# A change to a kernel

A Trainium2 kernel in Tile. Each change is traced through the code before it is run; then its result is given, and at the end why.

## The inputs

The reference program's inputs, by name, type and shape:

~~~text
x: float32 [16, 192, 56, 56]
L0_conv_Wk: float32 [192, 192]
L0_conv_Wv: float32 [192, 192]
L0_conv_Wr: float32 [192, 192]
L0_conv_Wo: float32 [192, 192]
L0_conv_ln_g: float32 [192]
L0_conv_ln_b: float32 [192]
L0_conv_w_decay: float32 [192]
L0_conv_u: float32 [192]
L1_conv_Wk: float32 [192, 192]
L1_conv_Wv: float32 [192, 192]
L1_conv_Wr: float32 [192, 192]
L1_conv_Wo: float32 [192, 192]
L1_conv_ln_g: float32 [192]
L1_conv_ln_b: float32 [192]
L1_conv_w_decay: float32 [192]
L1_conv_u: float32 [192]
L2_conv_Wk: float32 [192, 192]
L2_conv_Wv: float32 [192, 192]
L2_conv_Wr: float32 [192, 192]
L2_conv_Wo: float32 [192, 192]
L2_conv_ln_g: float32 [192]
L2_conv_ln_b: float32 [192]
L2_conv_w_decay: float32 [192]
L2_conv_u: float32 [192]
L3_conv_conv_w: float32 [192, 384]
L3_conv_conv_b: float32 [192]
L3_conv_bn_gamma: float32 [192]
L3_conv_bn_beta: float32 [192]
L3_conv_bn_mean: float32 [192]
L3_conv_bn_var: float32 [192]
~~~

## The kernel

This version passes the check below.

~~~python
from contextlib import ExitStack
import numpy as np
import concourse.bass as bass
import concourse.tile as tile
from concourse import mybir
from concourse._compat import with_exitstack
F32 = mybir.dt.float32
AF = mybir.ActivationFunctionType
ALU = mybir.AluOpType
P = 128
C = 192
H = 56
W = 56
T = H * W
CH = 224
NCH = T // CH
WCOLS = 448
SHIFT = 2 * W
NEG_INF = -1e38
EPS = 1e-5
NLAYERS = 3
TABLES = "natural_log_exp_and_others"
NPAR = 4
GAMMA_, BETA_, DECAY_, U_ = range(4)
CONVB, BNG, BNB, BNM, BNV = range(NPAR * NLAYERS, NPAR * NLAYERS + 5)
NVEC = NPAR * NLAYERS + 5
@with_exitstack
def kernel_body(ctx: ExitStack, tc: tile.TileContext, x, wproj, wconv, wconst, ones, vecs, out):
    nc = tc.nc
    V, S, G, PE = nc.vector, nc.scalar, nc.gpsimd, nc.tensor
    npairs = x.shape[0] // 2
    const = ctx.enter_context(tc.tile_pool(name="const", bufs=1))
    big = ctx.enter_context(tc.tile_pool(name="big", bufs=3))
    work = ctx.enter_context(tc.tile_pool(name="work", bufs=20))
    half = ctx.enter_context(tc.tile_pool(name="half", bufs=4))
    small = ctx.enter_context(tc.tile_pool(name="small", bufs=2))
    psum = ctx.enter_context(tc.tile_pool(name="psum", bufs=3, space=bass.MemoryType.PSUM))
    psvar = ctx.enter_context(tc.tile_pool(name="psvar", bufs=1, space=bass.MemoryType.PSUM))
    AC = slice(0, 3, 2)
    ngen = [0]
    def name(s):
        ngen[0] += 1
        return f"{s}_{ngen[0]}"
    def wtile(s, n=CH):
        return work.tile([P, 3, n], F32, tag="w", name=name(s))
    def pstile(s):
        return psum.tile([P, 3, 256], F32, tag="ps", name=name(s))
    def dram_parts(ap, pr, lo, n):
        b0, b1 = 2 * pr, 2 * pr + 1
        cols = slice(lo, lo + n)
        return [
            (slice(0, P), 0, ap[b0, 0:P, cols]),
            (slice(0, 64), 1, ap[b0, P:C, cols]),
            (slice(64, P), 1, ap[b1, P:C, cols]),
            (slice(0, P), 2, ap[b1, 0:P, cols]),
        ]
    def load_x(pr):
        xt = big.tile([P, 3, T], F32, tag="big", name=name("x"))
        n = T // 2
        for lo in range(0, T, n):
            for rows, j, d in dram_parts(x, pr, lo, n):
                nc.sync.dma_start(xt[rows, j, lo : lo + n], d)
        return xt
    x_cur = load_x(0)
    vec = const.tile([P, NVEC, 2], F32, tag="vec", name="vec")
    nc.scalar.dma_start(vec, vecs)
    gmat = const.tile([P, WCOLS], F32, tag="gmat", name="gmat")
    cmat = const.tile([P, WCOLS], F32, tag="cmat", name="cmat")
    nc.scalar.dma_start(gmat, wconst[0])
    nc.scalar.dma_start(cmat, wconst[1])
    one = const.tile([P, P], F32, tag="one", name="one")
    nc.scalar.dma_start(one, ones)
    wsb = []
    for l in range(NLAYERS):
        ws = []
        for i in range(4):
            w = const.tile([P, WCOLS], F32, tag=f"w{l}_{i}", name=f"w{l}_{i}")
            nc.scalar.dma_start(w, wproj[l, i])
            ws.append(w)
        wsb.append(ws)
    wcx = const.tile([P, WCOLS], F32, tag="wcx", name="wcx")
    wcj = const.tile([P, WCOLS], F32, tag="wcj", name="wcj")
    nc.scalar.dma_start(wcx, wconv[0])
    nc.scalar.dma_start(wcj, wconv[1])
    eps = const.tile([P, 1], F32, tag="eps", name="eps")
    G.memset(eps, EPS)
    def project(ps, terms, n):
        last = len(terms) - 1
        for j in (0, 2):
            rows = slice(0, 64) if j == 0 else slice(64, P)
            for i, (w, r) in enumerate(terms):
                PE.matmul(ps[:, j, :n], w[:, 0:P], r(slice(0, P), j), start=(i == 0), stop=False)
                PE.matmul(ps[:, j, :n], w[rows, C : C + P], r(rows, 1), start=False, stop=(i == last))
            if j == 0:
                for i, (w, r) in enumerate(terms):
                    PE.matmul(ps[:, 1, :n], w[:, C + P : WCOLS], r(slice(0, P), 1), start=(i == 0), stop=False)
                    PE.matmul(ps[0:64, 1, :n], w[:, P:C], r(slice(0, P), 0), start=False, stop=(i == last))
                    PE.matmul(ps[64:P, 1, :n], w[:, P:C], r(slice(0, P), 2), start=False, stop=(i == last))
    def of(t):
        return lambda rows, j: t[rows, j, :]
    def by_channel(fn):
        fn(AC, 0)
        fn(slice(1, 2), 1)
    def layer_params(l):
        b = NPAR * l
        w = const.tile([P, 2], F32, tag=f"dec{l}", name=f"dec{l}")
        nw = const.tile([P, 2], F32, tag=f"ndec{l}", name=f"ndec{l}")
        S.activation(nw, vec[:, b + DECAY_, :], AF.Exp)
        V.tensor_scalar(w, nw, -1.0, None, ALU.mult)
        wo = wsb[l][3]
        bt = small.tile([P, 3, 1], F32, tag="s3", name=name("lnb"))
        V.tensor_copy(bt[:, 0, :], vec[:, b + BETA_, 0:1])
        V.tensor_copy(bt[:, 1, :], vec[:, b + BETA_, 1:2])
        V.tensor_copy(bt[:, 2, :], vec[:, b + BETA_, 0:1])
        ps = pstile("pswob")
        project(ps, [(wo, of(bt))], 1)
        wob = const.tile([P, 2], F32, tag=f"wob{l}", name=f"wob{l}")
        V.tensor_copy(wob[:, 0:1], ps[:, 0, 0:1])
        V.tensor_copy(wob[:, 1:2], ps[:, 1, 0:1])
        V.tensor_scalar(wo[:, 0:C], wo[:, 0:C], vec[:, b + GAMMA_, 0:1], None, ALU.mult)
        V.tensor_scalar(wo[:, C:WCOLS], wo[:, C:WCOLS], vec[:, b + GAMMA_, 1:2], None, ALU.mult)
        return w, nw, vec[:, b + U_, :], wob
    def conv_params():
        inv = const.tile([P, 2], F32, tag="inv", name="inv")
        cb = const.tile([P, 2], F32, tag="cb", name="cb")
        tmp = const.tile([P, 2], F32, tag="cbt", name="cbt")
        S.activation(inv, vec[:, BNV, :], AF.Sqrt, bias=eps)
        V.reciprocal(inv, inv)
        V.tensor_mul(inv, inv, vec[:, BNG, :])
        V.tensor_sub(tmp, vec[:, CONVB, :], vec[:, BNM, :])
        V.tensor_mul(tmp, tmp, inv)
        V.tensor_add(cb, tmp, vec[:, BNB, :])
        return inv, cb
    params = [layer_params(l) for l in range(NLAYERS)]
    conv_inv, conv_bias = conv_params()
    def new_stats():
        return small.tile([P, 3, NCH, 6], F32, tag="stats", name=name("stats"))
    def chunk_stats(stats, xt, c):
        for j in range(3):
            V.bn_stats(stats[:, j, c, :], xt[:, j, c * CH : (c + 1) * CH])
    def group_norm(stats):
        mv = small.tile([P, 3, 2], F32, tag="mv", name=name("mv"))
        for j in range(3):
            V.bn_aggr(mv[:, j, :], stats[:, j, :, :].rearrange("p c s -> p (c s)"))
        ps = pstile("psgm")
        project(ps, [(gmat, lambda rows, j: mv[rows, j, 0:1])], 1)
        nm = small.tile([P, 3, 1], F32, tag="nm", name=name("nm"))
        V.tensor_scalar(nm, ps[:, :, 0:1], -1.0, None, ALU.mult)
        t = small.tile([P, 3, 1], F32, tag="gt", name=name("gt"))
        V.tensor_add(t, mv[:, :, 0:1], nm)
        V.tensor_mul(t, t, t)
        V.tensor_add(t, t, mv[:, :, 1:2])
        ps = pstile("psgv")
        project(ps, [(gmat, of(t))], 1)
        rstd = small.tile([P, 3, 1], F32, tag="rstd", name=name("rstd"))
        tc.keep_in_program_order(S.activation(rstd, ps[:, :, 0:1], AF.Sqrt, bias=eps))
        V.reciprocal(rstd, rstd)
        return nm, rstd
    def normalize(dst, xt, c, nm, rstd):
        for j in range(3):
            G.tensor_scalar(dst[:, j, :], xt[:, j, c * CH : (c + 1) * CH], nm[:, j, :], rstd[:, j, :], ALU.add, ALU.mult)
    class Chunk:
        pass
    def pipeline(chunks, stages):
        todo = []
        for c in chunks:
            s = Chunk()
            s.c, s.cols, s.prev = c, slice(c * CH, (c + 1) * CH), todo[-1] if todo else None
            todo.append(s)
        for step in range(len(todo) + max(lag for _, lag in stages)):
            for stage, lag in stages:
                if 0 <= step - lag < len(todo):
                    stage(todo[step - lag])
    def wkv_stages(prm, k, wv, fwd):
        w, nw, u, _ = prm
        if fwd:
            first, last, before, after = 0, CH, slice(0, CH), slice(1, CH + 1)
            order = slice(None, None, 1)
        else:
            first, last, before, after = CH, 0, slice(1, CH + 1), slice(0, CH)
            order = slice(None, None, -1)
        def scan(s, key, init, data0, data1, op0, op1):
            t = wtile(key, CH + 1)
            if s.prev is None:
                G.memset(t[:, :, first : first + 1], init)
                start = t[:, :, first : first + 1]
            else:
                start = getattr(s.prev, key)[:, :, last : last + 1]
                G.tensor_copy(t[:, :, first : first + 1], start)
            for j in range(3):
                V.tensor_tensor_scan(
                    t[:, j, after][:, order], data0(j), data1[:, j, :][:, order], start[:, j, :], op0, op1
                )
            setattr(s, key, t)
        def weights(s):
            kc = k[:, :, s.cols]
            scan(s, "o", NEG_INF, lambda j: w[:, j % 2 : j % 2 + 1].to_broadcast([P, CH]), kc, ALU.add, ALU.max)
            d = wtile("d")
            V.tensor_sub(d, kc, s.o[:, :, before])
            s.a2, s.b2, s.a, s.bw = wtile("a2"), wtile("b2"), wtile("a"), wtile("bw")
            def clamps(js, i):
                col = slice(i, i + 1)
                S.activation(s.a2[:, js, :], d[:, js, :], AF.Relu, bias=nw[:, col], scale=1.0)
                S.activation(s.b2[:, js, :], d[:, js, :], AF.Relu, bias=w[:, col], scale=-1.0)
                V.tensor_scalar(s.a[:, js, :], d[:, js, :], u[:, col], 0.0, ALU.add, ALU.max)
                V.tensor_scalar(s.bw[:, js, :], d[:, js, :], u[:, col], 0.0, ALU.add, ALU.min)
            by_channel(clamps)
            S.activation(s.a2, s.a2, AF.Exp, scale=-1.0)
            S.activation(s.b2, s.b2, AF.Exp, scale=-1.0)
            S.activation(s.a, s.a, AF.Exp, scale=-1.0)
            S.activation(s.bw, s.bw, AF.Exp)
        def sums(s):
            v_ps = pstile("vps")
            project(v_ps, [(wv, of(s.xn))], CH)
            v = v_ps[:, :, :CH]
            a2 = lambda j: s.a2[:, j, :][:, order]
            scan(s, "q", 0.0, a2, s.b2, ALU.mult, ALU.add)
            s.den = wtile("den")
            G.tensor_mul(s.den, s.a, s.q[:, :, before])
            G.tensor_add(s.den, s.den, s.bw)
            bv = wtile("bv")
            V.tensor_mul(bv, s.b2, v)
            s.num = wtile("num")
            V.tensor_mul(s.num, s.bw, v)
            scan(s, "p", 0.0, a2, bv, ALU.mult, ALU.add)
            V.tensor_mul(s.a, s.a, s.p[:, :, before])
            V.tensor_add(s.num, s.num, s.a)
        def inverse(s):
            s.inv = wtile("inv")
            S.activation(s.inv, s.den, AF.Ln)
            S.activation(s.inv, s.inv, AF.Exp, scale=-1.0)
            G.tensor_mul(s.den, s.den, s.inv)
        def minus_y(s, dst):
            V.tensor_mul(s.num, s.num, s.inv)
            V.scalar_tensor_tensor(dst, s.den, 2.0, s.num, ALU.subtract, ALU.mult)
        return weights, sums, inverse, minus_y
    def wkv_layer(l, xt, stats):
        _, _, _, wob = prm = params[l]
        wk, wv, wr, wo = wsb[l]
        nm, rstd = group_norm(stats)
        tc.keep_in_program_order(S.preload_act_table_set(TABLES))
        k = big.tile([P, 3, T], F32, tag="big", name=name("k"))
        yf = big.tile([P, 3, T], F32, tag="big", name=name("yf"))
        new = new_stats()
        def keys(s):
            s.xn = wtile("xn")
            normalize(s.xn, xt, s.c, nm, rstd)
            kps = pstile("kps")
            project(kps, [(wk, of(s.xn))], CH)
            S.activation(k[:, :, s.cols], kps[:, :, :CH], AF.Copy)
        weights, sums, inverse, minus_y = wkv_stages(prm, k, wv, True)
        def forward_out(s):
            minus_y(s, yf[:, :, s.cols])
        pipeline(
            range(NCH),
            [(keys, 0), (sums, 1), (inverse, 1), (forward_out, 1), (weights, 0)],
        )
        def gate(s):
            s.xn = wtile("xn")
            normalize(s.xn, xt, s.c, nm, rstd)
            rps = pstile("rps")
            project(rps, [(wr, of(s.xn))], CH)
            s.sg = wtile("sg")
            e = wtile("e")
            r = rps[:, :, :CH]
            S.activation(s.sg, r, AF.Relu, scale=-1.0)
            S.activation(e, r, AF.Abs)
            S.activation(e, e, AF.Exp, scale=-1.0)
            S.activation(e, e, AF.Ln, bias=1.0)
            G.tensor_add(s.sg, s.sg, e)
            S.activation(s.sg, s.sg, AF.Exp, scale=-1.0)
        weights, sums, inverse, minus_y = wkv_stages(prm, k, wv, False)
        def mix(s):
            h = s.inv
            minus_y(s, h)
            V.tensor_add(h, h, yf[:, :, s.cols])
            V.scalar_tensor_tensor(h, h, -0.5, s.sg, ALU.mult, ALU.mult)
            cps = pstile("cps")
            project(cps, [(cmat, of(h))], CH)
            s.hc = wtile("hc")
            S.activation(s.hc, cps[:, :, :CH], AF.Copy)
        def variance(s):
            sq = wtile("sq")
            G.tensor_mul(sq, s.hc, s.hc)
            vp = psvar.tile([P, 2, 512], F32, tag="var", name=name("var"))
            for i, rows in ((0, slice(0, 64)), (1, slice(64, P))):
                PE.matmul(vp[:, i, :CH], one, sq[:, 2 * i, :], start=True, stop=False)
                PE.matmul(vp[:, i, :CH], one[rows, :], sq[rows, 1, :], start=False, stop=True)
            ve = half.tile([P, 2, CH], F32, tag="h", name=name("ve"))
            s.rs = rs = half.tile([P, 2, CH], F32, tag="h", name=name("rs"))
            t = half.tile([P, 2, CH], F32, tag="h", name=name("nt"))
            S.activation(ve, vp[:, :, :CH], AF.Identity, bias=eps)
            S.activation(rs, ve, AF.Ln)
            S.activation(rs, rs, AF.Exp, scale=-0.5)
            G.tensor_mul(t, rs, rs)
            G.tensor_mul(t, t, ve)
            G.tensor_scalar(t, t, -0.5, 1.5, ALU.mult, ALU.add)
            G.tensor_mul(rs, rs, t)
        def project_out(s):
            ops = pstile("ops")
            project(ops, [(wo, of(s.hc))], CH)
            y, rs = wtile("y"), s.rs
            V.tensor_mul(y[:, AC, :], ops[:, AC, :CH], rs)
            V.tensor_mul(y[0:64, 1, :], ops[0:64, 1, :CH], rs[0:64, 0, :])
            V.tensor_mul(y[64:P, 1, :], ops[64:P, 1, :CH], rs[64:P, 1, :])
            def residual(js, i):
                V.scalar_tensor_tensor(
                    xt[:, js, s.cols], y[:, js, :], wob[:, i : i + 1], xt[:, js, s.cols], ALU.add, ALU.add
                )
            by_channel(residual)
            chunk_stats(new, xt, s.c)
        pipeline(
            reversed(range(NCH)),
            [(inverse, 1), (gate, 0), (variance, 2), (weights, 0), (sums, 0), (project_out, 2), (mix, 1)],
        )
        return new
    def graph_conv(pr, xt, xn, nm, rstd):
        for c in range(NCH):
            normalize(xn[:, :, c * CH : (c + 1) * CH], xt, c, nm, rstd)
        for c in range(NCH):
            lo = c * CH
            cols = slice(lo, lo + CH)
            m, ml = wtile("m"), wtile("ml")
            cuts = [(0, CH)] if 0 < c < NCH - 1 else [(0, SHIFT), (SHIFT, CH - SHIFT)]
            for off, n in cuts:
                up, dn = (lo + off - SHIFT) % T, (lo + off + SHIFT) % T
                V.tensor_max(m[:, :, off : off + n], xn[:, :, up : up + n], xn[:, :, dn : dn + n])
            xr = xn[:, :, cols].rearrange("p j (r w) -> p j r w", w=W)
            mr = ml.rearrange("p j (r w) -> p j r w", w=W)
            V.tensor_max(mr[:, :, :, 2 : W - 2], xr[:, :, :, 0 : W - 4], xr[:, :, :, 4:W])
            V.tensor_max(mr[:, :, :, 0:2], xr[:, :, :, W - 2 : W], xr[:, :, :, 2:4])
            V.tensor_max(mr[:, :, :, W - 2 : W], xr[:, :, :, W - 4 : W - 2], xr[:, :, :, 0:2])
            V.tensor_max(m, m, ml)
            V.tensor_max(m, m, xn[:, :, cols])
            G.tensor_sub(m, m, xn[:, :, cols])
            ps = pstile("cv")
            project(ps, [(wcx, lambda rows, j: xn[rows, j, cols]), (wcj, of(m))], CH)
            g = wtile("g")
            def gelu(js, i):
                S.activation(
                    g[:, js, :], ps[:, js, :CH], AF.Gelu,
                    bias=conv_bias[:, i : i + 1], scale=conv_inv[:, i : i + 1],
                )
            by_channel(gelu)
            V.tensor_add(xt[:, :, cols], xt[:, :, cols], g)
            if c % 2 == 1:
                for rows, j, dst in dram_parts(out, pr, lo - CH, 2 * CH):
                    nc.sync.dma_start(dst, xt[rows, j, lo - CH : lo + CH])
    for pr in range(npairs):
        xt = x_cur
        stats = new_stats()
        for c in range(NCH):
            chunk_stats(stats, xt, c)
        for l in range(NLAYERS):
            stats = wkv_layer(l, xt, stats)
        nm, rstd = group_norm(stats)
        xn = big.tile([P, 3, T], F32, tag="big", name=name("xn"))
        if pr + 1 < npairs:
            x_cur = load_x(pr + 1)
        graph_conv(pr, xt, xn, nm, rstd)
def _pack(w):
    z = np.zeros((P, WCOLS), w.dtype)
    z[:, 0:C] = w[0:P, :]
    z[0:64, C : C + P] = w[P:C, 0:P]
    z[64:P, C : C + P] = w[P:C, 0:P]
    z[0:64, C + P : C + P + 64] = w[P:C, P:C]
    z[64:P, C + P + 64 : WCOLS] = w[P:C, P:C]
    return z
def _column(v):
    return np.stack([v[0:P], np.concatenate([v[P:C], v[P:C]])], axis=1)
def _lay_out(inputs):
    x = np.asarray(inputs["x"])
    x = x.reshape(x.shape[0], C, T)
    layer = [{k: np.asarray(inputs[f"L{l}_conv_{k}"]) for k in ("Wk", "Wv", "Wr", "Wo", "ln_g", "ln_b", "w_decay", "u")} for l in range(NLAYERS)]
    conv = {k: np.asarray(inputs[f"L3_conv_{k}"]) for k in ("conv_w", "conv_b", "bn_gamma", "bn_beta", "bn_mean", "bn_var")}
    wproj = np.stack([np.stack([_pack(q[k].T) for k in ("Wk", "Wv", "Wr", "Wo")]) for q in layer])
    wconv = np.stack([_pack(conv["conv_w"][:, 0:C].T), _pack(conv["conv_w"][:, C : 2 * C].T)])
    cols = []
    for q in layer:
        cols += [_column(q[k]) for k in ("ln_g", "ln_b", "w_decay", "u")]
    cols += [_column(conv[k]) for k in ("conv_b", "bn_gamma", "bn_beta", "bn_mean", "bn_var")]
    vecs = np.stack(cols, axis=1)
    group = np.kron(np.eye(32), np.full((6, 6), 1.0 / 6)).astype(np.float32)
    centre = (np.eye(C) - 1.0 / C).astype(np.float32)
    wconst = np.stack([_pack(group), _pack(centre)])
    ones = np.full((P, P), 1.0 / C, np.float32)
    return {"x": x, "wproj": wproj, "wconv": wconv, "wconst": wconst, "ones": ones, "vecs": vecs}
def kernel(**inputs):
    import concourse.bacc as _bacc
    from concourse.bass_utils import run_bass_kernel_spmd as _run
    shape = tuple(np.asarray(inputs["x"]).shape)
    nc = _bacc.Bacc("TRN2", target_bir_lowering=False, num_devices=1)
    arrays, args = {}, []
    for key, a in _lay_out(inputs).items():
        a = np.ascontiguousarray(a)
        arrays[f"in_{key}_dram"] = a
        args.append(nc.dram_tensor(f"in_{key}_dram", a.shape, mybir.dt.from_np(a.dtype), kind="ExternalInput").ap())
    args.append(nc.dram_tensor("out_0_dram", (shape[0], C, T), F32, kind="ExternalOutput").ap())
    with tile.TileContext(nc) as tc:
        kernel_body(tc, *args)
    r = _run(nc, [arrays], core_ids=[0])
    return r.results[0]["out_0_dram"].reshape(shape)
~~~

## The check

Each version is built for the chip and then run in the instruction-level simulator with its race detector on. The run must end, and the outputs must be finite and agree with the reference within bounds. A version can fail by a data race, a semaphore race, a deadlock, NaN or inf, wrong values, a read of memory that it has not written, or a refusal by the build. The simulator fills memory that was never written with NaN and refuses most reads of bytes that still belong to an earlier tile. Tile gives a tile its slot at its first write; tiles of one tag take their slots in the order in which the code first writes them, while other ready work may be reordered; a deadlock over slots is found when the kernel is built.

## Change 1, to the kernel above

~~~diff
--- before.py
+++ after.py
@@ -5,6 +5,7 @@
 from concourse import mybir
 from concourse._compat import with_exitstack
 F32 = mybir.dt.float32
+I32 = mybir.dt.int32
 AF = mybir.ActivationFunctionType
 ALU = mybir.AluOpType
 P = 128
@@ -20,12 +21,19 @@
 EPS = 1e-5
 NLAYERS = 3
 TABLES = "natural_log_exp_and_others"
+L = 448
+NL = T // L
+FCOLS = 640
+SUM_MAX = 1e15
+EDGE_MIN = 1e-16
+UW_MIN, UW_MAX = -4.0, 16.0
+MEAN_MAX = 16.0
 NPAR = 4
 GAMMA_, BETA_, DECAY_, U_ = range(4)
 CONVB, BNG, BNB, BNM, BNV = range(NPAR * NLAYERS, NPAR * NLAYERS + 5)
 NVEC = NPAR * NLAYERS + 5
 @with_exitstack
-def kernel_body(ctx: ExitStack, tc: tile.TileContext, x, wproj, wconv, wconst, ones, vecs, out):
+def general_path(ctx: ExitStack, tc: tile.TileContext, x, wproj, wconv, wconst, ones, vecs, out):
     nc = tc.nc
     V, S, G, PE = nc.vector, nc.scalar, nc.gpsimd, nc.tensor
     npairs = x.shape[0] // 2
@@ -358,6 +366,421 @@
         if pr + 1 < npairs:
             x_cur = load_x(pr + 1)
         graph_conv(pr, xt, xn, nm, rstd)
+@with_exitstack
+def fast_path(ctx: ExitStack, tc: tile.TileContext, flag, x, wproj, wfold, wcfold, wconst, sums, picks, vecs, out):
+    nc = tc.nc
+    V, S, G, PE = nc.vector, nc.scalar, nc.gpsimd, nc.tensor
+    npairs = x.shape[0] // 2
+    const = ctx.enter_context(tc.tile_pool(name="fconst", bufs=1))
+    wpool = ctx.enter_context(tc.tile_pool(name="fweights", bufs=1))
+    keep = ctx.enter_context(tc.tile_pool(name="fkeep", bufs=1))
+    work = ctx.enter_context(tc.tile_pool(name="fwork", bufs=6))
+    row = ctx.enter_context(tc.tile_pool(name="frow", bufs=2))
+    small = ctx.enter_context(tc.tile_pool(name="fsmall", bufs=2))
+    psum = ctx.enter_context(tc.tile_pool(name="fpsum", bufs=8, space=bass.MemoryType.PSUM))
+    AC = slice(0, 3, 2)
+    LO, HI = slice(0, 64), slice(64, P)
+    ngen = [0]
+    def name(s):
+        ngen[0] += 1
+        return f"{s}_{ngen[0]}"
+    def wtile(s):
+        return work.tile([P, 3, L], F32, tag="w", name=name(s))
+    def bank(s):
+        return psum.tile([P, 512], F32, tag="ps", name=name(s))
+    def stile(s, n=1):
+        return small.tile([P, 3, n], F32, tag=s, name=name(s))
+    def by_channel(fn):
+        fn(AC, 0)
+        fn(slice(1, 2), 1)
+    def column(j):
+        return slice(j % 2, j % 2 + 1)
+    def load_x(pr):
+        tiles = []
+        b0, b1 = 2 * pr, 2 * pr + 1
+        for c in range(NL):
+            t = keep.tile([P, 3, L + 1], F32, tag=f"s{pr % 2}c{c}", name=name("x"))
+            cols = slice(c * L, (c + 1) * L)
+            nc.sync.dma_start(t[:, 0, 0:L], x[b0, 0:P, cols])
+            nc.sync.dma_start(t[LO, 1, 0:L], x[b0, P:C, cols])
+            nc.sync.dma_start(t[HI, 1, 0:L], x[b1, P:C, cols])
+            nc.sync.dma_start(t[:, 2, 0:L], x[b1, 0:P, cols])
+            tiles.append(t)
+        return tiles
+    x_next = load_x(0)
+    vec = const.tile([P, NVEC, 2], F32, tag="vec", name="fvec")
+    nc.scalar.dma_start(vec, vecs)
+    gmat = const.tile([P, WCOLS], F32, tag="gmat", name="fgmat")
+    nc.scalar.dma_start(gmat, wconst[0])
+    ones = const.tile([P, 3, 32], F32, tag="sums", name="fsums")
+    nc.scalar.dma_start(ones, sums)
+    pick = const.tile([P, 3, P], F32, tag="picks", name="fpicks")
+    nc.scalar.dma_start(pick, picks)
+    wos = []
+    for l in range(NLAYERS):
+        w = const.tile([P, WCOLS], F32, tag=f"wo{l}", name=f"fwo{l}")
+        nc.scalar.dma_start(w, wproj[l, 3])
+        wos.append(w)
+    eps = const.tile([P, 1], F32, tag="eps", name="feps")
+    G.memset(eps, EPS)
+    eps4 = const.tile([P, 1], F32, tag="eps4", name="feps4")
+    G.memset(eps4, 4 * EPS)
+    def load_weights(l):
+        kv = wpool.tile([P, 2, FCOLS], F32, tag="kv", name=name("wkv"))
+        nc.scalar.dma_start(kv, wfold[l, :, 0:2, :])
+        r = wpool.tile([P, 1, FCOLS], F32, tag="r", name=name("wr"))
+        nc.scalar.dma_start(r, wfold[l, :, 2:3, :])
+        return kv, r
+    def packed(w):
+        return lambda j, k: {
+            (0, 0): w[:, 0:P], (2, 0): w[:, 0:P],
+            (0, 1): w[LO, C : C + P], (2, 1): w[HI, C : C + P],
+            (1, 1): w[:, C + P : WCOLS], (1, 0): w[:, P:C], (1, 2): w[:, P:C],
+        }[j, k]
+    def folded(w):
+        return lambda j, k: {
+            (0, 0): w[:, 0:P], (2, 0): w[:, C : C + P],
+            (0, 1): w[LO, 2 * C : 2 * C + P], (2, 1): w[HI, 2 * C : 2 * C + P],
+            (1, 1): w[:, 2 * C + P : FCOLS], (1, 0): w[:, P:C], (1, 2): w[:, C + P : 2 * C],
+        }[j, k]
+    def project(ps, terms, n):
+        last = len(terms) - 1
+        for i, (w, r) in enumerate(terms):
+            PE.matmul(ps[0][:, :n], w(0, 0), r(slice(0, P), 0), start=(i == 0), stop=False)
+            PE.matmul(ps[2][:, :n], w(2, 0), r(slice(0, P), 2), start=(i == 0), stop=False)
+            PE.matmul(ps[0][:, :n], w(0, 1), r(LO, 1), start=False, stop=(i == last))
+            PE.matmul(ps[2][:, :n], w(2, 1), r(HI, 1), start=False, stop=(i == last))
+        project_rest(ps[1], terms, n)
+    def project_rest(ps, terms, n):
+        last = len(terms) - 1
+        for i, (w, r) in enumerate(terms):
+            PE.matmul(ps[:, :n], w(1, 1), r(slice(0, P), 1), start=(i == 0), stop=False)
+            PE.matmul(ps[LO, :n], w(1, 0), r(slice(0, P), 0), start=False, stop=(i == last))
+            PE.matmul(ps[HI, :n], w(1, 2), r(slice(0, P), 2), start=False, stop=(i == last))
+    def project_small(ps, w, r, n):
+        for j, rows in ((0, LO), (2, HI)):
+            PE.matmul(ps[:, j * n : j * n + n], w(j, 0), r(slice(0, P), j), start=True, stop=False)
+            PE.matmul(ps[:, j * n : j * n + n], w(j, 1), r(rows, 1), start=False, stop=True)
+        project_rest(ps[:, n : 2 * n], [(w, r)], n)
+    def banks(s):
+        return [bank(s) for _ in range(3)]
+    def of(t):
+        return lambda rows, j: t[rows, j, :]
+    NOK = 2 * 3 * NL + 3
+    ok = const.tile([P, NOK], F32, tag="ok", name="fok")
+    G.memset(ok, 1.0)
+    def require(cols, value, limit, op):
+        t = small.tile([P, cols.stop - cols.start], F32, tag=f"t{cols.stop - cols.start}", name=name("req"))
+        V.tensor_scalar(t, value, limit, None, op)
+        V.tensor_tensor(ok[:, cols], ok[:, cols], t, ALU.min)
+    def layer_params(l):
+        b = NPAR * l
+        dec = const.tile([P, 2], F32, tag=f"dec{l}", name=f"fdec{l}")
+        cc = const.tile([P, 2], F32, tag=f"cc{l}", name=f"fcc{l}")
+        edge = const.tile([P, 2], F32, tag=f"edge{l}", name=f"fedge{l}")
+        w = small.tile([P, 2], F32, tag="p2", name=name("w"))
+        S.activation(w, vec[:, b + DECAY_, :], AF.Exp)
+        S.activation(dec, w, AF.Exp, scale=-1.0)
+        S.activation(edge, w, AF.Exp, scale=-float(T))
+        uw = small.tile([P, 2], F32, tag="p2", name=name("uw"))
+        V.tensor_sub(uw, vec[:, b + U_, :], w)
+        require(slice(0, 2), uw, UW_MIN, ALU.is_ge)
+        require(slice(0, 2), uw, UW_MAX, ALU.is_le)
+        S.activation(cc, uw, AF.Exp)
+        V.tensor_scalar(cc, cc, -1.0, None, ALU.add)
+        wo = wos[l]
+        bt = stile("lnb")
+        for j in range(3):
+            V.tensor_copy(bt[:, j, :], vec[:, b + BETA_, column(j)])
+        ps = banks("pswob")
+        project(ps, [(packed(wo), of(bt))], 1)
+        wob = const.tile([P, 2], F32, tag=f"wob{l}", name=f"fwob{l}")
+        V.tensor_copy(wob[:, 0:1], ps[0][:, 0:1])
+        V.tensor_copy(wob[:, 1:2], ps[1][:, 0:1])
+        V.tensor_scalar(wo[:, 0:C], wo[:, 0:C], vec[:, b + GAMMA_, 0:1], None, ALU.mult)
+        V.tensor_scalar(wo[:, C:WCOLS], wo[:, C:WCOLS], vec[:, b + GAMMA_, 1:2], None, ALU.mult)
+        rest = small.tile([P, C], F32, tag="rest", name=name("rest"))
+        V.tensor_copy(rest[:, 0:P], wo[:, C : C + P])
+        V.tensor_copy(rest[LO, P:C], wo[LO, C + P : C + P + 64])
+        V.tensor_copy(rest[HI, P:C], wo[HI, C + P + 64 : WCOLS])
+        ps = banks("psctr")
+        project(ps, [(packed(cmat), lambda rows, j: rest[rows, :] if j == 1 else wo[rows, 0:C])], C)
+        V.tensor_copy(wo[:, 0:C], ps[0][:, 0:C])
+        V.tensor_copy(wo[:, C : C + P], ps[1][:, 0:P])
+        V.tensor_copy(wo[LO, C + P : C + P + 64], ps[1][LO, P:C])
+        V.tensor_copy(wo[HI, C + P + 64 : WCOLS], ps[1][HI, P:C])
+        return dec, cc, edge, wob, packed(wo)
+    def conv_params():
+        inv = const.tile([P, 2], F32, tag="inv", name="finv")
+        cb = const.tile([P, 2], F32, tag="cb", name="fcb")
+        tmp = const.tile([P, 2], F32, tag="cbt", name="fcbt")
+        S.activation(inv, vec[:, BNV, :], AF.Sqrt, bias=eps)
+        V.reciprocal(inv, inv)
+        V.tensor_mul(inv, inv, vec[:, BNG, :])
+        V.tensor_sub(tmp, vec[:, CONVB, :], vec[:, BNM, :])
+        V.tensor_mul(tmp, tmp, inv)
+        V.tensor_add(cb, tmp, vec[:, BNB, :])
+        return inv, cb
+    conv_inv, conv_bias = conv_params()
+    cmat = work.tile([P, 3, L], F32, tag="w", name="fcmat")[:, 0, :]
+    nc.scalar.dma_start(cmat, wconst[1])
+    params = [layer_params(l) for l in range(NLAYERS)]
+    def new_stats():
+        return small.tile([P, 3, NL, 6], F32, tag="stats", name=name("stats"))
+    def chunk_stats(stats, xs, c):
+        for j in range(3):
+            V.bn_stats(stats[:, j, c, :], xs[c][:, j, 0:L])
+    def group_norm(stats, xs, at):
+        mv = stile("mv", 2)
+        for j in range(3):
+            V.bn_aggr(mv[:, j, :], stats[:, j, :, :].rearrange("p c s -> p (c s)"))
+        t = stile("gt")
+        V.tensor_mul(t, mv[:, :, 0:1], mv[:, :, 0:1])
+        V.tensor_add(mv[:, :, 1:2], mv[:, :, 1:2], t)
+        ps = bank("psg")
+        project_small(ps, packed(gmat), of(mv), 2)
+        m = ps[:, 0:6].rearrange("p (j s) -> p j s", s=2)
+        nm = stile("nm")
+        V.tensor_scalar(nm, m[:, :, 0:1], -1.0, None, ALU.mult)
+        m2 = stile("m2")
+        V.tensor_mul(m2, nm, nm)
+        var = stile("var")
+        V.scalar_tensor_tensor(var, m2, -1.0, m[:, :, 1:2], ALU.mult, ALU.add)
+        V.tensor_scalar(var, var, EPS, None, ALU.add)
+        rstd = stile("rstd")
+        tc.keep_in_program_order(S.activation(rstd, var, AF.Ln))
+        tc.keep_in_program_order(S.activation(rstd, rstd, AF.Exp, scale=-0.5))
+        for c in at:
+            G.tensor_copy(xs[c][:, :, L : L + 1], nm)
+        V.tensor_mul(t, rstd, rstd)
+        V.tensor_mul(t, t, var)
+        V.tensor_scalar(t, t, -0.5, 1.5, ALU.mult, ALU.add)
+        V.tensor_mul(rstd, rstd, t)
+        V.scalar_tensor_tensor(var, var, MEAN_MAX, m2, ALU.mult, ALU.is_ge)
+        last = slice(2 * 3 * NL, 2 * 3 * NL + 3)
+        V.tensor_tensor(ok[:, last], ok[:, last], var[:, :, 0], ALU.min)
+        return rstd
+    def fold(eng, w, rstd):
+        eng.tensor_scalar(w[:, :, 0:C], w[:, :, 0:C], rstd[:, 0, :], None, ALU.mult)
+        eng.tensor_scalar(w[:, :, C : 2 * C], w[:, :, C : 2 * C], rstd[:, 2, :], None, ALU.mult)
+        eng.tensor_scalar(w[:, :, 2 * C : FCOLS], w[:, :, 2 * C : FCOLS], rstd[:, 1, :], None, ALU.mult)
+    def bias_column(ps, tag):
+        b = stile(tag)
+        for j in range(3):
+            V.tensor_copy(b[:, j, :], ps[j][:, L : L + 1])
+        return b
+    class Chunk:
+        pass
+    def pipeline(chunks, stages):
+        todo = []
+        for c in chunks:
+            s = Chunk()
+            s.c, s.prev = c, todo[-1] if todo else None
+            todo.append(s)
+        for step in range(len(todo) + max(lag for _, lag in stages)):
+            for stage, lag in stages:
+                if 0 <= step - lag < len(todo):
+                    stage(todo[step - lag])
+    def wkv_layer(l, pr, xs, stats, weights):
+        dec, cc, edge, wob, wo = params[l]
+        wkv, wr = weights
+        rstd = group_norm(stats, xs, (0, NL - 1))
+        fold(V, wkv, rstd)
+        fold(G, wr, rstd)
+        wk, wv, wg = folded(wkv[:, 0, :]), folded(wkv[:, 1, :]), folded(wr[:, 0, :])
+        new = new_stats()
+        acc = small.tile([P, 2, 3, NL], F32, tag="acc", name=name("acc"))
+        ek = [keep.tile([P, 3, L], F32, tag=f"ek{c}", name=name("ek")) for c in range(NL)]
+        ekv = [keep.tile([P, 3, L], F32, tag=f"ekv{c}", name=name("ekv")) for c in range(NL)]
+        yf = [keep.tile([P, 3, L + 1], F32, tag=f"s{(pr + 1) % 2}c{c}", name=name("yf")) for c in range(NL)]
+        bias = {}
+        def product(s, what, w, tag):
+            ps = banks(what)
+            n = L if s.prev is not None else L + 1
+            project(ps, [(w, lambda rows, j: xs[s.c][rows, j, 0:n])], n)
+            if s.prev is None:
+                bias[what] = bias_column(ps, tag)
+            return ps, bias[what]
+        def scan(s, key, data, order):
+            t = wtile(key)
+            last = L - 1 if order.step == 1 else 0
+            for j in range(3):
+                init = 0.0 if s.prev is None else getattr(s.prev, key)[:, j, last : last + 1]
+                V.tensor_tensor_scan(
+                    t[:, j, order], dec[:, column(j)].to_broadcast([P, L]), data[:, j, order], init, ALU.mult, ALU.add
+                )
+            setattr(s, key, t)
+        def bonus(dst, e, state):
+            by_channel(lambda js, i: V.scalar_tensor_tensor(
+                dst[:, js, 0:L], e[:, js, :], cc[:, i : i + 1], state[:, js, :], ALU.mult, ALU.add))
+        def invert(t):
+            S.activation(t, t, AF.Ln)
+            S.activation(t, t, AF.Exp, scale=-1.0)
+        ahead = slice(0, L, 1)
+        def keys(s):
+            ps, b = product(s, "kps", wk, "kb")
+            for j in range(3):
+                S.activation(
+                    ek[s.c][:, j, :], ps[j][:, 0:L], AF.Exp, bias=b[:, j, :], accum_out=acc[:, 0, j, s.c : s.c + 1]
+                )
+        def values(s):
+            ps, b = product(s, "vps", wv, "vb")
+            for j in range(3):
+                V.scalar_tensor_tensor(
+                    ekv[s.c][:, j, :], ps[j][:, 0:L], b[:, j, :], ek[s.c][:, j, :], ALU.add, ALU.mult
+                )
+        def forward_q(s):
+            scan(s, "q", ek[s.c], ahead)
+            s.den = wtile("den")
+            bonus(s.den, ek[s.c], s.q)
+            invert(s.den)
+        def forward_p(s):
+            scan(s, "p", ekv[s.c], ahead)
+            bonus(yf[s.c], ekv[s.c], s.p)
+        def forward_y(s):
+            G.tensor_mul(yf[s.c][:, :, 0:L], yf[s.c][:, :, 0:L], s.den)
+        pipeline(range(NL), [(keys, 0), (values, 0), (forward_q, 0), (forward_p, 0), (forward_y, 0)])
+        for edge_c, col in ((0, 0), (NL - 1, L - 1)):
+            t = stile("edge")
+            by_channel(lambda js, i: V.tensor_scalar(
+                t[:, js, :], ek[edge_c][:, js, col : col + 1], edge[:, i : i + 1], EDGE_MIN, ALU.mult, ALU.is_ge))
+            V.tensor_tensor(ok[:, 0:3], ok[:, 0:3], t[:, :, 0], ALU.min)
+        back = slice(None, None, -1)
+        def gate(s):
+            ps, b = product(s, "rps", wg, "rb")
+            if s.prev is None:
+                V.tensor_scalar(b, b, -1.0, None, ALU.mult)
+            s.sg = wtile("sg")
+            for j in range(3):
+                S.activation(
+                    s.sg[:, j, :], ps[j][:, 0:L], AF.Exp, bias=b[:, j, :], scale=-1.0,
+                    accum_out=acc[:, 1, j, s.c : s.c + 1],
+                )
+            S.activation(s.sg, s.sg, AF.Ln, bias=1.0)
+            S.activation(s.sg, s.sg, AF.Exp, scale=-1.0)
+        def backward_q(s):
+            scan(s, "q", ek[s.c], back)
+            bonus(ek[s.c], ek[s.c], s.q)
+            invert(ek[s.c])
+        def backward_p(s):
+            scan(s, "p", ekv[s.c], back)
+            bonus(ekv[s.c], ekv[s.c], s.p)
+        def mix(s):
+            s.h = yf[s.c][:, :, 0:L]
+            y = ekv[s.c]
+            G.tensor_mul(y, y, ek[s.c])
+            G.tensor_add(s.h, s.h, y)
+            G.tensor_mul(s.h, s.h, s.sg)
+        def norm(s):
+            sq = wtile("sq")
+            S.activation(sq, s.h, AF.Square)
+            st = bank("st")
+            for i, (t, a, b) in enumerate(((s.h, 0, 1), (s.h, 2, 2), (sq, 0, 1), (sq, 2, 2))):
+                PE.matmul(st[32 * i : 32 * i + 32, :L], ones[:, 0, :], t[:, a, :], start=True, stop=False)
+            for i, (t, a, b) in enumerate(((s.h, 0, 1), (s.h, 2, 2), (sq, 0, 1), (sq, 2, 2))):
+                PE.matmul(st[32 * i : 32 * i + 32, :L], ones[:, b, :], t[:, 1, :], start=False, stop=True)
+            rs = row.tile([P, L], F32, tag="rs", name=name("rs"))
+            S.activation(rs[HI, :], st[LO, :L], AF.Square)
+            V.tensor_sub(rs[HI, :], st[HI, :L], rs[HI, :])
+            S.activation(rs[HI, :], rs[HI, :], AF.Ln, bias=eps4[HI, :])
+            S.activation(rs[HI, :], rs[HI, :], AF.Exp, scale=-0.5)
+            for j in range(3):
+                ps = bank("rsb")
+                PE.matmul(ps[:, :L], pick[HI, j, :], rs[HI, :], start=True, stop=True)
+                V.tensor_mul(s.h[:, j, :], s.h[:, j, :], ps[:, :L])
+        def project_out(s):
+            ps = banks("ops")
+            project(ps, [(wo, of(s.h))], L)
+            for j in range(3):
+                xj = xs[s.c][:, j, 0:L]
+                V.scalar_tensor_tensor(xj, ps[j][:, 0:L], wob[:, column(j)], xj, ALU.add, ALU.add)
+            chunk_stats(new, xs, s.c)
+        pipeline(
+            reversed(range(NL)),
+            [(gate, 0), (backward_q, 0), (norm, 1), (backward_p, 0), (project_out, 1), (mix, 0)],
+        )
+        require(slice(0, 2 * 3 * NL), acc.rearrange("p a j c -> p (a j c)"), SUM_MAX, ALU.is_le)
+        return new
+    def graph_conv(pr, xs, stats, next_stats, x_next):
+        w = wpool.tile([P, 2, FCOLS], F32, tag="kv", name=name("wcv"))
+        nc.scalar.dma_start(w, wcfold)
+        rstd = group_norm(stats, xs, (0,))
+        V.tensor_sub(w[:, 0, :], w[:, 0, :], w[:, 1, :])
+        fold(V, w, rstd)
+        bias = stile("cvb")
+        def rolled(lo, n):
+            parts, off = [], 0
+            while off < n:
+                c, a = divmod((lo + off) % T, L)
+                k = min(n - off, L - a)
+                parts.append((off, c, a, k))
+                off += k
+            return parts
+        for c in range(NL):
+            xc = xs[c]
+            m, ml = work.tile([P, 3, L + 1], F32, tag="w", name=name("m")), wtile("ml")
+            up, dn = rolled(c * L - SHIFT, L), rolled(c * L + SHIFT, L)
+            cuts = sorted({o for o, _, _, _ in up + dn} | {L})
+            for a, b in zip(cuts, cuts[1:]):
+                (uc, ua), (dc, da) = [
+                    next((pc, pa + a - po) for po, pc, pa, pk in parts if po <= a < po + pk) for parts in (up, dn)
+                ]
+                V.tensor_max(m[:, :, a:b], xs[uc][:, :, ua : ua + b - a], xs[dc][:, :, da : da + b - a])
+            for j in range(3):
+                xr = xc[:, j, 0:L].rearrange("p (r w) -> p r w", w=W)
+                mr = ml[:, j, :].rearrange("p (r w) -> p r w", w=W)
+                V.tensor_max(mr[:, :, 2 : W - 2], xr[:, :, 0 : W - 4], xr[:, :, 4:W])
+                V.tensor_max(mr[:, :, 0:2], xr[:, :, W - 2 : W], xr[:, :, 2:4])
+                V.tensor_max(mr[:, :, W - 2 : W], xr[:, :, W - 4 : W - 2], xr[:, :, 0:2])
+            V.tensor_max(m[:, :, 0:L], m[:, :, 0:L], ml)
+            V.tensor_max(m[:, :, 0:L], m[:, :, 0:L], xc[:, :, 0:L])
+            n = L
+            if c == 0:
+                V.tensor_copy(m[:, :, L : L + 1], xc[:, :, L : L + 1])
+                n = L + 1
+            ps = banks("cv")
+            project(ps, [(folded(w[:, 0, :]), lambda rows, j: xc[rows, j, 0:n]), (folded(w[:, 1, :]), lambda rows, j: m[rows, j, 0:n])], n)
+            if c == 0:
+                for j in range(3):
+                    V.tensor_scalar(
+                        bias[:, j, :], ps[j][:, L : L + 1], conv_inv[:, column(j)], conv_bias[:, column(j)], ALU.mult, ALU.add
+                    )
+            g = ml
+            for j in range(3):
+                S.activation(g[:, j, :], ps[j][:, 0:L], AF.Gelu, bias=bias[:, j, :], scale=conv_inv[:, column(j)])
+            V.tensor_add(g, g, xc[:, :, 0:L])
+            b0, b1 = 2 * pr, 2 * pr + 1
+            cols = slice(c * L, (c + 1) * L)
+            nc.sync.dma_start(out[b0, 0:P, cols], g[:, 0, :])
+            nc.sync.dma_start(out[b0, P:C, cols], g[LO, 1, :])
+            nc.sync.dma_start(out[b1, P:C, cols], g[HI, 1, :])
+            nc.sync.dma_start(out[b1, 0:P, cols], g[:, 2, :])
+            if x_next is not None:
+                chunk_stats(next_stats, x_next, c)
+    stats = new_stats()
+    for c in range(NL):
+        chunk_stats(stats, x_next, c)
+    for pr in range(npairs):
+        xs = x_next
+        for l in range(NLAYERS):
+            stats = wkv_layer(l, pr, xs, stats, load_weights(l))
+        more = pr + 1 < npairs
+        x_next = load_x(pr + 1) if more else None
+        next_stats = new_stats() if more else None
+        graph_conv(pr, xs, stats, next_stats, x_next)
+        stats = next_stats
+    least = small.tile([P, 1], F32, tag="least", name="fleast")
+    V.tensor_reduce(least, ok, mybir.AxisListType.X, ALU.min)
+    ps = bank("psok")
+    PE.matmul(ps[0:32, 0:1], ones[:, 0, :], least, start=True, stop=True)
+    V.tensor_scalar(flag, ps[0:1, 0:1], (P - 0.5) / C, None, ALU.is_lt)
+def kernel_body(tc: tile.TileContext, x, wproj, wconv, wconst, ones, vecs, wfold, wcfold, sums, picks, out):
+    with tc.tile_pool(name="flag", bufs=1) as pool:
+        flag = pool.tile([1, 1], I32, tag="flag", name="flag")
+        fast_path(tc, flag, x, wproj, wfold, wcfold, wconst, sums, picks, vecs, out)
+        again = tc.nc.values_load(flag[0:1, 0:1], min_val=0, max_val=1)
+        with tc.If(again > 0):
+            general_path(tc, x, wproj, wconv, wconst, ones, vecs, out)
 def _pack(w):
     z = np.zeros((P, WCOLS), w.dtype)
     z[:, 0:C] = w[0:P, :]
@@ -366,6 +789,9 @@
     z[0:64, C + P : C + P + 64] = w[P:C, P:C]
     z[64:P, C + P + 64 : WCOLS] = w[P:C, P:C]
     return z
+def _pack_fold(w):
+    z = _pack(w)
+    return np.concatenate([z[:, 0:C], z], axis=1)
 def _column(v):
     return np.stack([v[0:P], np.concatenate([v[P:C], v[P:C]])], axis=1)
 def _lay_out(inputs):
@@ -374,7 +800,10 @@
     layer = [{k: np.asarray(inputs[f"L{l}_conv_{k}"]) for k in ("Wk", "Wv", "Wr", "Wo", "ln_g", "ln_b", "w_decay", "u")} for l in range(NLAYERS)]
     conv = {k: np.asarray(inputs[f"L3_conv_{k}"]) for k in ("conv_w", "conv_b", "bn_gamma", "bn_beta", "bn_mean", "bn_var")}
     wproj = np.stack([np.stack([_pack(q[k].T) for k in ("Wk", "Wv", "Wr", "Wo")]) for q in layer])
-    wconv = np.stack([_pack(conv["conv_w"][:, 0:C].T), _pack(conv["conv_w"][:, C : 2 * C].T)])
+    wfold = np.stack([np.stack([_pack_fold(q[k].T) for k in ("Wk", "Wv", "Wr")], axis=1) for q in layer])
+    halves = [conv["conv_w"][:, 0:C].T, conv["conv_w"][:, C : 2 * C].T]
+    wconv = np.stack([_pack(h) for h in halves])
+    wcfold = np.stack([_pack_fold(h) for h in halves], axis=1)
     cols = []
     for q in layer:
         cols += [_column(q[k]) for k in ("ln_g", "ln_b", "w_decay", "u")]
@@ -384,7 +813,12 @@
     centre = (np.eye(C) - 1.0 / C).astype(np.float32)
     wconst = np.stack([_pack(group), _pack(centre)])
     ones = np.full((P, P), 1.0 / C, np.float32)
-    return {"x": x, "wproj": wproj, "wconv": wconv, "wconst": wconst, "ones": ones, "vecs": vecs}
+    sums = np.zeros((P, 3, 32), np.float32)
+    sums[:, 0, :] = sums[0:64, 1, :] = sums[64:P, 2, :] = 1.0 / C
+    picks = np.zeros((P, 3, P), np.float32)
+    picks[64, 0, :] = picks[64, 1, 0:64] = picks[96, 1, 64:P] = picks[96, 2, :] = 1.0
+    return {"x": x, "wproj": wproj, "wconv": wconv, "wconst": wconst, "ones": ones, "vecs": vecs,
+            "wfold": wfold, "wcfold": wcfold, "sums": sums, "picks": picks}
 def kernel(**inputs):
     import concourse.bacc as _bacc
     from concourse.bass_utils import run_bass_kernel_spmd as _run
~~~

### Trace

1. Hunks, in order.
- Adds `I32`.
- Adds `L = 448`, `NL = 7`, `FCOLS = 640` and the guard limits.
- Renames the old body `general_path`.
- Adds `fast_path`: SBUF pools `fconst`, `fweights`, `fkeep` (tags `s0c*`, `s1c*`, `ek*`, `ekv*`), `fwork` (6 slots), `frow`, `fsmall`; PSUM `fpsum`, 8 one-bank slots. A new `kernel_body` loads `flag` and runs `general_path` under `tc.If`.
- Adds `_pack_fold` (192 + 448 = 640 columns).
- Adds `wfold`, `wcfold`.
- Adds `sums`, `picks`; the dict order equals the parameter order of `kernel_body`.

2. Does SBUF hold `fast_path`? Bytes per partition, padded to 32:
- `fkeep`: 14 × 5408 + 14 × 5376 = 150976.
- `fwork`: `m` is 3 × 449 × 4 = 5388, padded 5408; × 6 = 32448.
- `fweights` 5120 + 2560 = 7680; `frow` 3584.
- `fconst`: 160 + 1792 + 384 + 1536 + 5376 + 64 + 192 + 384 + 96 = 9984.
- `fsmall`: (768 + 512 + 192 + 192 + 15 × 32) × 2 = 4288; `flag` 32.

Total 208992. The Trainium skill, "SBUF — State Buffer", gives about 208 KiB usable. About 3,800 bytes remain. These pools, all but `flag`, close when `fast_path` returns, before `general_path` opens its own.

3. Can tag `w` deadlock? Forward, chunk 3 writes `q`, `den`, `p` while `q` and `p` of chunk 2 live: 5 of 6. Backward, each step writes `sg`, `q`, `sq` (previous chunk), `p`. The previous `sg` was last read in the earlier `mix`, the previous `q` by the scan of the new `q`. At `p`, at most `sg`, `q`, `sq`, old `p`, new `p` are held. `cmat` takes one slot only during `layer_params`. No cycle.

4. Tags `s0c*`/`s1c*`: pair 0 keeps `xs` in `s0`, `yf` in `s1`. `load_x(1)` takes `s1` after layer 2's `project_out` releases `yf`; pair 1's `yf` takes `s0` after `graph_conv` of pair 0. Each wait is on earlier code. PSUM per backward step: 3 `rps`, `st`, 3 `rsb`, 3 `ops`, each read out right after its matmuls, so 8 slots rotate.

5. Who writes column `L` before it is read? `product` uses `n = L + 1` only when `s.prev is None`: chunk 0 forward, chunk 6 backward. `group_norm(stats, xs, (0, NL - 1))` writes exactly those with `G.tensor_copy(xs[c][:, :, L : L + 1], nm)`. `graph_conv` uses chunk 0 with `(0,)` and fills `m[:, :, L : L + 1]`. Column `L` of `yf` is never read. `rs` is written and read on `HI` only. All 42 entries of `acc` get an `accum_out` before `require`. 449 columns fit one bank.

6. `project_small` puts three groups in one bank: columns 0:2, 4:6, 2:4. The Trainium skill, "PSUM — Partial Sum Buffer", says a starting matmul clears the written-bits of the bank's quadrants, not the data. Each group finishes before the next `start=True`, so the sums survive. In `project_rest` the full-partition start sets columns 2:4, and the `LO` and `HI` writes add.

7. Is that bank a row-tile collision? `w(0, 1)` uses rows 0:64 and `w(2, 1)` rows 64:128, both into `psg`; the same page warns that different row tiles of one tiling mode collide in one bank and quadrant. Between them stands `PE.matmul(ps[:, 4:6], w(2, 0), ..., start=True)`, a full 128-row matmul onto the columns that the `HI` matmul then adds to. It occupies both row groups, and matmuls start and complete in program order, so the two 64-row tiles are not in flight side by side. How the race detector treats this is not printed. In `project` the two tiles go to `ps[0]` and `ps[2]`, separate banks.

8. `norm`: four groups in `st`, partitions 0, 32, 64, 96, one quadrant each, so the four starts do not clear each other; all contract 128 rows. Quadrants hold mean of b0, mean of b1, mean square of b0, of b1 (`sums[0:64, 1]`, `sums[64:P, 2]` select the image). `rs[64:96]` becomes b0's variance, `rs[96:128]` b1's, matching `picks[64, ...]` and `picks[96, ...]`. `tensor_sub` takes one PSUM input. `h` lacks the factor 0.5, so it is doubled, and `eps4 = 4 * EPS` compensates exactly.

9. The recurrence. The passing code forms `den` proportional to `q_prev + e^(u+k)`. The new scan gives `q_t = dec * q_prev + ek`, and `bonus` adds `cc * ek` with `cc = e^(u-w) - 1`, giving `dec * (q_prev + e^u * ek)`. The numerator carries the same `dec`, which cancels. `last` is 447 for `ahead`, 0 for `back`. In `backward_q`, `ek` is overwritten after its own scan; `ekv` was formed in the forward pass. `den` stays positive, so `Ln` is finite.

10. Folding. Columns 0:192 take `rstd[:, 0]`, 192:384 `rstd[:, 2]`, 384:640 `rstd[:, 1]`; `folded` reads (2,0) at 192:320, (1,2) at 320:384, (1,1) at 512:640. The product of column `L` is the folded weight times `nm`, the needed bias; `gate` negates it once for `scale=-1.0`. `kv` and `r` are reloaded each layer, so scaling does not compound. `wob` is taken before gamma; `rest` holds input rows 128:192, so `psctr` yields the centred `wo`.

11. `graph_conv`. c = 0: up starts at 3024, chunk 6 offset 336, 112 long; down starts at 112, crossing at offset 336; cuts 0, 112, 336, 448. c = 3 and c = 6 cut the same, and c = 6 wraps down into chunk 0. `xs` is not overwritten. With positive `rstd` the maximum commutes with normalising, and `(Wx - Wj) xn + Wj max` equals the old sum. The bias is `b * conv_inv + conv_bias`, as `Gelu` needs.

12. The flag. All ones give 128/192, above 127.5/192, so `flag` is 0; a failing partition gives 1. `edge` can underflow to 0 for a strong decay, which merely selects `general_path`, the passing body, and it rewrites all of `out` from `x`. `flag` is written by VectorE before `values_load`. The ordering of that load and of the second `out` stores is generated by Tile and is not printed. GpSimd touches SBUF only.

13. Weighing. No fault is certain: space fits by about 3,800 bytes, every read has a writer, and the algebra matches. The riskiest new access is the pair of 64-row matmuls into `psg`, closed by the full-row `start=True` matmul between them in `project_small`. Behind it rank the narrow space margin and the conditional block. The forecast is a pass.

Verdict before the run: it passes the check (chance of passing: 60 in 100).

### Result

The version failed with a data race.

~~~text
PsumBankConflict: PSUM bank conflict (core 0): PE WRITE(psg_49_341) and the earlier PE WRITE(psg_49_341) both use PSUM bank 5, partitions 0-31, and nothing orders them: the earlier instruction is PE instruction #44 and engine PE is only synchronized with PE instructions through #42. PSUM collision: two Tensor Engine matmuls from different row tiles (stationary operands at SBUF partitions 0 and 64, tiling mode 64x128) write the same PSUM bank quadrant (partitions 0-127 and 0-127) without ordering. The PE array runs different row tiles of one tiling mode concurrently; on trn2 this is NRT error 1004 (PSUM_COLLISION) at 4 or more fp32 columns per matmul and silently wrong sums at 1-2 columns.
Prior Instruction I-343 :  PE Matmult out=[dt.float32@psg_49_341_set:[[512, 128], [1, 2]]] in=[dt.float32@mv_47_334_set+2:[[6, 64], [1, 2]], dt.float32@fgmat_117_set+192:[[448, 64], [1, 128]]] start_tensor_calc=False stop_tensor_calc=True tile_size=(64, 128) tile_position=(0, 0) 
Current Instruction I-345 :  PE Matmult out=[dt.float32@psg_49_341_set+4:[[512, 128], [1, 2]]] in=[dt.float32@mv_47_334_set+386:[[6, 64], [1, 2]], dt.float32@fgmat_117_set+28864:[[448, 64], [1, 128]]] start_tensor_calc=False stop_tensor_calc=True tile_size=(64, 128) tile_position=(64, 0) 
~~~

## Trying a fix

In `project_small`, I-343 is the `j = 0` closing matmul: `w(0, 1)` is `w[LO, C : C + P]`, tile position (0, 0), columns 0:2. I-345 is the `j = 2` one, `w[HI, C : C + P]`, position (64, 0), columns 4:6. Both write bank 5 of `psg_49_341`, and the added `bank("psg")` with `PE.matmul(ps[:, j * n : j * n + n], ...)` sets this off. The full-row start that step 7 relies on is only queued between them; PE is synchronized only through #42. A repair can give the two row tiles separate banks. `project` already does so, with `LO` in `ps[0]` and `HI` in `ps[2]`; three small copies then rebuild `m`. `variance` uses separate banks, and `norm` never puts both row tiles in one bank.

~~~diff
--- before.py
+++ after.py
@@ -458,9 +458,4 @@
             PE.matmul(ps[LO, :n], w(1, 0), r(slice(0, P), 0), start=False, stop=(i == last))
             PE.matmul(ps[HI, :n], w(1, 2), r(slice(0, P), 2), start=False, stop=(i == last))
-    def project_small(ps, w, r, n):
-        for j, rows in ((0, LO), (2, HI)):
-            PE.matmul(ps[:, j * n : j * n + n], w(j, 0), r(slice(0, P), j), start=True, stop=False)
-            PE.matmul(ps[:, j * n : j * n + n], w(j, 1), r(rows, 1), start=False, stop=True)
-        project_rest(ps[:, n : 2 * n], [(w, r)], n)
     def banks(s):
         return [bank(s) for _ in range(3)]
@@ -538,7 +533,9 @@
         V.tensor_mul(t, mv[:, :, 0:1], mv[:, :, 0:1])
         V.tensor_add(mv[:, :, 1:2], mv[:, :, 1:2], t)
-        ps = bank("psg")
-        project_small(ps, packed(gmat), of(mv), 2)
-        m = ps[:, 0:6].rearrange("p (j s) -> p j s", s=2)
+        ps = banks("psg")
+        project(ps, [(packed(gmat), of(mv))], 2)
+        m = stile("gm", 2)
+        for j in range(3):
+            V.tensor_copy(m[:, j, :], ps[j][:, 0:2])
         nm = stile("nm")
         V.tensor_scalar(nm, m[:, :, 0:1], -1.0, None, ALU.mult)
~~~

Each bank of the group average now sees at most one 64-row tile, and a reused slot waits for the VectorE copy out of it. The new tag `gm` takes 2 × 32 bytes of the about 3,800 left, and three of eight PSUM slots are held only until the copies. The sums are unchanged. What stays open is a fault that the early stop hid, in the space, the conditional block or the guard; a pass is more likely than not. Chance of passing: 77 in 100.

The patched version passed the check.

The pass confirms that separate banks for the two row tiles close the reported race and that the check finds no second fault; the patched version was not run on a chip. The patch cures the fault: each 64-row tile of the group average now has its own bank. It gives up the packing of the three groups into one bank, for three PSUM slots and three VectorE copies. The printed code shows no other place to mend.

## Why change 1 failed

The rule is the one that step 7 cites: different row tiles of one tiling mode must not write one bank and quadrant at once, and software must synchronise them. Disjoint columns do not help. Tile adds nothing beyond queue order directly between two TensorE accesses to one bank of one tile.

Before the change, layout protected the same pair: in `[P, 3, 256]` fp32, slice 2 starts at byte 2048, the second bank.

Whether a full-row matmul in between prevents the overlap on a chip is unsettled (not run).

The trace in hindsight. Step 7 found the pair and the rule, then closed it wrongly: "matmuls start and complete in program order, so the two 64-row tiles are not in flight side by side". The Trainium skill, "TensorE: Matmul & The Clock Gate", gives ordered starts and ordered ends, yet shows row tiles running concurrently. Ordered starts and ends do not imply that one matmul ends before a later one starts. The step assumed without support that a full-row matmul acts as a barrier, and it admitted that the detector's treatment was unknown.

The printed code showed one `bank("psg")` for both `LO` and `HI`, while the passing `project` and the new `banks` give them separate banks, the layout that the patched version takes up. Step 13 repeated the false closure and should have forecast a failure by a data race. The space total of 208992 bytes in step 2 recounts correctly.

To carry over. When a change packs several small matmul outputs into one PSUM bank, list the start partition and row count of each stationary operand. Two different row tiles of one tiling mode writing the same bank and quadrant need a cure such as separate banks or quadrants, operands on one row tile such as full-row operands, or a wait or an explicit drain; queue order with another matmul between them was not accepted as ordering here.
